# A change to a kernel

A Trainium2 kernel in raw Bass for eight cores. Each change is traced through the code before it is run; then its result is given, and at the end why.

## The inputs

From the reference program:

~~~python
kernel_name = 'mk_prb_d1_jaxref_2048_968005'
def setup_inputs(seed: int = 0):
    np.random.seed(seed)
    _w = jnp.asarray
    def _L0_attn_setup():
        import jax, jax.numpy as jnp
        import numpy as np
        HIDDEN = 2048
        INTER = 4096
        KCONV = 4096
        DT_RANK = 128
        SSM_N = 16
        B_SZ, SEQ = (2, 4096)
        key = jax.random.key(seed)
        ks = jax.random.split(key, 8)
        s = 0.02
        return {'hidden_states': jax.random.normal(ks[0], (B_SZ, SEQ, HIDDEN), jnp.float32), 'W_in': jax.random.normal(ks[1], (2 * INTER, HIDDEN), jnp.float32) * s, 'conv_w': jax.random.normal(ks[2], (INTER, KCONV), jnp.float32) * s, 'W_x': jax.random.normal(ks[3], (DT_RANK + 2 * SSM_N, INTER), jnp.float32) * s, 'W_dt': jax.random.normal(ks[4], (INTER, DT_RANK), jnp.float32) * s, 'b_dt': jax.random.normal(ks[5], (INTER,), jnp.float32) * s, 'D': jnp.ones((INTER,), jnp.float32), 'W_out': jax.random.normal(ks[6], (HIDDEN, INTER), jnp.float32) * s}
    _L0_attn_in = _L0_attn_setup()
    def _L0_ffn_setup():
        import jax, jax.numpy as jnp
        import numpy as np
        B, P = (32, 256)
        DIMS = [2048, 4096, 4096, 2048]
        key = jax.random.key(seed)
        ks = jax.random.split(key, 7)
        def lin(k, fan_out, fan_in):
            s = 1.0 / np.sqrt(fan_in)
            return jax.random.uniform(k, (fan_out, fan_in), jnp.float32, -s, s)
        return {'classifier_input': jax.random.normal(ks[0], (B, P, DIMS[0]), jnp.float32), 'W1': lin(ks[1], DIMS[1], DIMS[0]), 'b1': jax.random.uniform(ks[2], (DIMS[1],), jnp.float32, -0.02, 0.02), 'W2': lin(ks[3], DIMS[2], DIMS[1]), 'b2': jax.random.uniform(ks[4], (DIMS[2],), jnp.float32, -0.02, 0.02), 'W3': lin(ks[5], DIMS[3], DIMS[2]), 'b3': jax.random.uniform(ks[6], (DIMS[3],), jnp.float32, -0.02, 0.02)}
    _L0_ffn_in = _L0_ffn_setup()
    _d = {
        "L0_attn_hidden_states": _L0_attn_in["hidden_states"],
        "L0_attn_W_in": _L0_attn_in["W_in"],
        "L0_attn_conv_w": _L0_attn_in["conv_w"],
        "L0_attn_W_x": _L0_attn_in["W_x"],
        "L0_attn_W_dt": _L0_attn_in["W_dt"],
        "L0_attn_b_dt": _L0_attn_in["b_dt"],
        "L0_attn_D": _L0_attn_in["D"],
        "L0_attn_W_out": _L0_attn_in["W_out"],
        "L0_ffn_W1": _L0_ffn_in["W1"],
        "L0_ffn_b1": _L0_ffn_in["b1"],
        "L0_ffn_W2": _L0_ffn_in["W2"],
        "L0_ffn_b2": _L0_ffn_in["b2"],
        "L0_ffn_W3": _L0_ffn_in["W3"],
        "L0_ffn_b3": _L0_ffn_in["b3"],
    }
    _x0 = _d["L0_attn_hidden_states"]
    _d["L0_attn_hidden_states"] = jax.random.normal(jax.random.fold_in(jax.random.key(seed), 1), (1, 8192, 2048), dtype=_x0.dtype)
    del _x0
    return _d
~~~

## The kernel

This version passes the check below.

~~~python
import numpy as np
import ml_dtypes
from contextlib import ExitStack
import concourse.bass as bass
import concourse.mybir as mybir
from concourse.bass_utils import run_bass_kernel_spmd
F32 = mybir.dt.float32
F16 = mybir.dt.float16
BF16 = mybir.dt.bfloat16
AF = mybir.ActivationFunctionType
ALU = mybir.AluOpType
HID = 2048
INTER = 4096
SEQ = 8192
N_CORES = 8
TC = SEQ // N_CORES
NT = TC // 128
TH = 512
NPAIR = 16
NCH = 4
CW = 256
NRING = 7
BLK = {"11": 0, "22": 1, "12": 2, "21": 3}
FM = [
    dict(w="WX", nk=8, kind="copy", dst="X1S", src=None),
    dict(w="WZ", nk=8, kind="silu", dst="ZS", src=None),
    dict(w="W1", nk=8, kind="relu", bcol=0, dst="H1S", src=None),
    dict(w="WC", nk=16, kind="gate", dst="GS", src="X1S"),
    dict(w="W2", nk=16, kind="relu", bcol=32, dst="H2S", src="H1S"),
]
TM = [
    dict(w="WO", src="GS"),
    dict(w="W3", src="H2S"),
]
class Ctr:
    def __init__(self, name):
        self.name = name
        self.v = 0
        self.h = None
class Line:
    def __init__(self):
        self.ops = []
        self.met = {}
    def need(self, *toks):
        for t in toks:
            if t is None:
                continue
            c, v = t
            if self.met.get(c, 0) < v:
                self.met[c] = v
                self.ops.append(lambda e, c=c, v=v: e.wait_ge(c.h, v))
    def do(self, fn, c=None, n=1):
        if c is None:
            self.ops.append(fn)
            return None
        c.v += n
        self.ops.append(lambda e: fn(e).then_inc(c.h, n))
        return (c, c.v)
def build_program():
    nc = bass.Bass("TRN2", target_bir_lowering=False)
    dram = {}
    def din(name, shape, dt):
        dram[name] = nc.dram_tensor(name, shape, dt, kind="ExternalInput")
    din("X", [TC, HID], F32)
    for st in FM:
        din(st["w"], [128, NPAIR * 4 * st["nk"] * 128], F16)
    for st in TM:
        din(st["w"], [128, NCH * 4 * 16 * CW], F16)
    din("CONST", [128, 97], F32)
    din("IDH", [128, 128], BF16)
    din("BB3", [128, HID], F32)
    dram["OUT"] = nc.dram_tensor("OUT", [TC, HID], F32, kind="ExternalOutput")
    for name in ("X1S", "ZS", "H1S", "GS", "H2S"):
        dram[name] = nc.dram_tensor(name, [128, 4 * 16 * TH], BF16, kind="Internal")
    sp, pool, pe, dve, act = Line(), Line(), Line(), Line(), Line()
    ctrs = []
    def ctr(name):
        c = Ctr(name)
        ctrs.append(c)
        return c
    c_pe, c_act, c_dve, c_pool = ctr("pe"), ctr("act"), ctr("dve"), ctr("pool")
    c_wr = [ctr(f"wr{i}") for i in range(12)]
    c_wo = [ctr(f"wo{i}") for i in range(9)]
    c_xl = [ctr(f"xl{i}") for i in range(NT)]
    c_k = [ctr(f"k{i}") for i in range(2)]
    c_st = [ctr(f"st{i}") for i in range(3)]
    c_zl = [ctr(f"zl{i}") for i in range(3)]
    c_fl = [ctr(f"fl{i}") for i in range(7)]
    c_hl = [ctr(f"hl{i}") for i in range(4)]
    c_bx = [ctr(f"bx{i}") for i in range(2)]
    c_b3 = ctr("b3")
    c_res = [ctr(f"res{i}") for i in range(2)]
    c_end = [ctr(f"end{i}") for i in range(2)]
    c_rs = [ctr(f"rs{i}") for i in range(NRING)]
    with ExitStack() as ctx:
        def sb(name, cols, dt):
            return ctx.enter_context(nc.sbuf_tensor(name, [128, cols], dt))
        sF = sb("sF", 7 * 8192, BF16)
        sW = sb("sW", 9 * 4096, F16)
        sM = sb("sM", 5120, F32)
        sST = sb("sST", NT * 32, F32)
        sCN = sb("sCN", 97, F32)
        sID = sb("sID", 128, BF16)
        ps = [ctx.enter_context(nc.psum_tensor(f"ps{b}", [128, 512], F32)) for b in range(8)]
        for c in ctrs:
            c.h = ctx.enter_context(nc.semaphore(c.name))
        def f_at(slot, dt=BF16, lo=0, n=8192):
            ap = sF[:, slot * 8192 + lo:slot * 8192 + lo + n]
            return ap if dt == BF16 else ap.bitcast(dt)
        def f_f32(slot, half):
            return sF[:, slot * 8192 + half * 4096:slot * 8192 + (half + 1) * 4096].bitcast(F32)
        def e_buf(i):
            return sM[:, i * 512:(i + 1) * 512]
        def fbuf(i):
            return sM[:, 1024 + i * 512:1024 + (i + 1) * 512]
        def stg(i, q=None):
            ap = sM[:, 2048 + i * 1024:2048 + (i + 1) * 1024].bitcast(BF16)
            return ap if q is None else ap[:, q * 512:(q + 1) * 512]
        def ring(i):
            return sM[:, 1024 + i * 512:1024 + (i + 1) * 512]
        def b3_at(half):
            c0 = 1024 + NRING * 512 + half * CW
            return sM[:, c0:c0 + CW].unsqueeze(1).broadcast_to([128, 2, CW])
        def by_tiles(ap):
            return ap.rearrange("p (b i) -> p b i", b=2)
        tk_cn = act.do(lambda e: e.dma_start(sCN[:], dram["CONST"][:]), c_k[0], 16)
        tk_id = act.do(lambda e: e.dma_start(sID[:], dram["IDH"][:]), c_k[1], 16)
        def xt(j):
            if j < 6:
                return f_f32(4 + j // 2, j % 2)
            return sW[:, (j - 2) * 4096:(j - 1) * 4096].bitcast(F32)
        def xtm(j):
            return sM[:, (j % 4) * 1024:(j % 4 + 1) * 1024].bitcast(BF16)
        tk_x = {}
        tk_norm = {}
        def load_x(j):
            tk_x[j] = sp.do(lambda e: e.dma_start(xt(j), dram["X"][j * 128:(j + 1) * 128, :]),
                            c_xl[j], 16)
        pairs = [(si, p) for si in range(len(FM)) for p in range(NPAIR)]
        NG = len(pairs)
        gran = [None] * 18
        tk_wr = {}
        raw_at = {}
        def raw_base(g):
            nk = FM[pairs[g][0]]["nk"]
            return (g % 6) * 4096 if nk == 8 else ((g - 48) % 3) * 8192
        holder = [None] * 12
        next_w = [0]
        def load_ready(upto, ahead):
            while next_w[0] < min(NG, upto + 1 + ahead):
                g = next_w[0]
                n4 = 4 * FM[pairs[g][0]]["nk"] * 128
                places = range(raw_base(g) // 2048, (raw_base(g) + n4) // 2048)
                if any(holder[x] is not None and holder[x] > upto for x in places):
                    return
                load_w(g)
                for x in places:
                    holder[x] = g
                next_w[0] += 1
        def load_w(g):
            si, p = pairs[g]
            st = FM[si]
            nk = st["nk"]
            n = nk * 128
            base = raw_base(g)
            raw_at[g] = base
            g0, gn = base // 2048, 4 * n // 2048
            ci = 2 * (base // 4096)
            toks = [None, None]
            for a in ((1, 0) if g == 0 else (0, 1)):
                sp.need(*[gran[x] for x in range(g0 + a * gn // 2, g0 + (a + 1) * gn // 2)])
                c0 = (p * 4 + 2 * a) * n
                toks[a] = sp.do(
                    lambda e, a=a, c0=c0, base=base, n=n, w=st["w"]:
                    e.dma_start(sW[:, base + 2 * a * n:base + (2 * a + 2) * n],
                                dram[w][:, c0:c0 + 2 * n]),
                    c_wr[ci + a], 16)
            tk_wr[g] = toks
        def w_at(g, m):
            n = FM[pairs[g][0]]["nk"] * 128
            if m in (3, 7, 6, 4):
                c0 = raw_at[g] + {3: 0, 7: 1, 6: 2, 4: 3}[m] * n
            else:
                c0 = 24576 + (g % 2) * 6144 + {5: 0, 2: 1, 1: 2}[m] * 2048
            return c0, n
        tk_w = {}
        def w_op(line, c, out, a, b, sub):
            return line.do(lambda e: e.tensor_tensor(out, a, b, ALU.subtract if sub else ALU.add), c)
        def w_sum(g, m):
            c0, n = w_at(g, m)
            raw = [sW[:, raw_at[g] + i * n:raw_at[g] + (i + 1) * n] for i in range(4)]
            out = sW[:, c0:c0 + n]
            a, b, sub = {5: (0, 1, False), 2: (2, 3, False), 1: (0, 3, False),
                         6: (2, 0, True), 7: (1, 3, True)}[m]
            dve.need(tk_wr[g][0] if m == 5 else None, tk_wr[g][1] if m != 5 else None)
            if m in (5, 2, 1):
                dve.need(gran[c0 // 2048])
            else:
                dve.need(tk_w[(g, {6: 2, 7: 5}[m])], tk_w[(g, 1)])
            tk_w[(g, m)] = w_op(dve, c_dve, out, raw[a], raw[b], sub)
        form = {}
        form_tok = {}
        rawblk = {}
        def f_sum(si, m, out, a, b, sub, dt, nchunk, n, toks):
            got = []
            w = n // nchunk
            for i in range(nchunk):
                dve.need(*toks)
                o, x, y = (v[:, i * w:(i + 1) * w] for v in (out, a, b))
                got.append(w_op(dve, c_dve, o, x, y, sub))
            form[(si, m)] = out
            form_tok[(si, m)] = got
        tk_pe = {}
        def product(key, si, m, bank, g, extra):
            st = FM[si]
            nk = st["nk"]
            c0, _ = w_at(g, m)
            rhs = form[(si, m)]
            ftok = form_tok[(si, m)]
            per = nk // len(ftok)
            if m in (3, 4):
                pe.need(tk_wr[g][0 if m == 3 else 1])
            else:
                pe.need(tk_w[(g, m)])
            pe.need(*extra)
            first = m in (5, 2, 1)
            for k in range(nk):
                if k % per == 0:
                    pe.need(ftok[k // per])
                last = k == nk - 1
                def mm(e, k=k, st0=(first and k == 0), last=last):
                    return e.matmul(ps[bank][:], sW[:, c0 + k * 128:c0 + (k + 1) * 128],
                                    rhs[:, k * TH:(k + 1) * TH], start=st0, stop=last,
                                    skip_group_check=True)
                tk = pe.do(mm, c_pe if last else None)
            tk_pe[key] = tk
        for j in range(NT):
            load_x(j)
        load_ready(-1, 4)
        tk_rstd, tk_evac, bank_tok = {}, {}, {}
        EVB = [4, 5, 6, 7]
        evac_of = {}
        ev_n = [0]
        def stats_dve(j):
            sbase = j * 32
            dve.need(tk_x[j])
            for q in range(4):
                t = dve.do(lambda e, q=q: e.bn_stats(sST[:, sbase + q * 6:sbase + q * 6 + 6],
                                                     xt(j)[:, q * 512:(q + 1) * 512]), c_dve)
            dve.need(t)
            return dve.do(lambda e: e.bn_aggr(sST[:, sbase + 24:sbase + 26],
                                              sST[:, sbase:sbase + 24]), c_dve)
        def rstd_act(j, tok):
            sbase = j * 32
            act.need(tok, tk_cn)
            t = act.do(lambda e: e.activation(sST[:, sbase + 26:sbase + 27], sST[:, sbase + 25:sbase + 26],
                                              AF.Ln, bias=sCN[:, 96:97], scale=1.0), c_act)
            act.need(t)
            tk_rstd[j] = act.do(lambda e: e.activation(sST[:, sbase + 27:sbase + 28],
                                                       sST[:, sbase + 26:sbase + 27],
                                                       AF.Exp, bias=0.0, scale=-0.5), c_act)
        def norm(j, line, c):
            sbase = j * 32
            line.need(tk_rstd[j], tk_x[j])
            if j >= 4:
                line.need(tk_tr[j - 4])
            tk_norm[j] = line.do(lambda e: e.tensor_scalar(
                xtm(j), xt(j), sST[:, sbase + 24:sbase + 25], sST[:, sbase + 27:sbase + 28],
                ALU.subtract, ALU.mult), c)
        def norm_halves(j):
            sbase = j * 32
            for q in (1, 0):
                dve.need(tk_rstd[j], tk_x[j], tk_tr[j - 4])
                tk_norm[j] = dve.do(lambda e, q=q: e.tensor_scalar(
                    xtm(j)[:, q * 1024:(q + 1) * 1024], xt(j)[:, q * 1024:(q + 1) * 1024],
                    sST[:, sbase + 24:sbase + 25], sST[:, sbase + 27:sbase + 28],
                    ALU.subtract, ALU.mult), c_dve)
                tk_half[(j, q)] = tk_norm[j]
        def negmean_dve(j):
            sbase = j * 32
            dve.need(tok_a[j])
            tk_neg[j] = dve.do(lambda e: e.tensor_scalar(
                sST[:, sbase + 29:sbase + 30], sST[:, sbase + 24:sbase + 25], -1.0, None, ALU.mult), c_dve)
        def nmr_act(j):
            sbase = j * 32
            act.need(tk_rstd[j], tk_neg[j])
            tk_nmr[j] = act.do(lambda e: e.activation(
                sST[:, sbase + 28:sbase + 29], sST[:, sbase + 29:sbase + 30], AF.Copy, bias=0.0,
                scale=sST[:, sbase + 27:sbase + 28]), c_act)
        def norm_act(j):
            sbase = j * 32
            act.need(tk_nmr[j], tk_x[j])
            if j >= 4:
                act.need(tk_tr[j - 4])
            tk_norm[j] = act.do(lambda e: e.activation(
                xtm(j), xt(j), AF.Identity, bias=sST[:, sbase + 28:sbase + 29],
                scale=sST[:, sbase + 27:sbase + 28]), c_act)
        tok_a = {}
        tk_nmr = {}
        tk_neg = {}
        tk_half = {}
        tk_tr = {}
        tr_tok = {}
        def transposes(j):
            pe.need(tk_id)
            for q in ((0, 1) if j < 4 else (1, 0)):
                pe.need(tk_half.get((j, q), tk_norm[j]))
                b = EVB[ev_n[0] % 4]
                pe.need(bank_tok.get(b))
                view = ps[b][:].bitcast(BF16)
                for kk in range(8):
                    k = q * 8 + kk
                    tok = pe.do(lambda e, k=k, kk=kk, view=view: e.transpose(
                        view[:, kk * 128:(kk + 1) * 128],
                        xtm(j)[:, k * 128:(k + 1) * 128], sID[:]), c_pe if kk == 7 else None)
                tr_tok[(j, q)] = (b, tok)
                ev_n[0] += 1
            tk_tr[j] = tok
        XN = {"22": (0, 0), "11": (0, 4096), "12": (2, 0), "21": (2, 4096)}
        def evac_tr(j, q, line):
            b, tok = tr_tok[(j, q)]
            blk = f"{q + 1}{j // 4 + 1}"
            s, lo = XN[blk]
            dst = f_at(s, F16, lo, 4096).rearrange("p (k t) -> p k t", k=8)[:, :, (j % 4) * 128:(j % 4 + 1) * 128]
            src = ps[b][:].bitcast(BF16).rearrange("p (k t) -> p k t", k=8)
            if line is dve:
                dve.need(tok)
                t = dve.do(lambda e: e.tensor_copy(dst, src), c_dve)
            else:
                act.need(tok)
                t = act.do(lambda e: e.activation(dst, src, AF.Copy, bias=0.0, scale=1.0), c_act)
            bank_tok[b] = evac_of[(j, q)] = t
            tk_evac.setdefault(blk, []).append(t)
        xn = {b: f_at(s, F16, lo, 4096) for b, (s, lo) in XN.items()}
        OUT1, OUT3, OUT4 = f_at(3, F16, 0, 4096), f_at(1, F16, 0, 4096), f_at(1, F16, 4096, 4096)
        def by_tile(ap, t):
            return ap.rearrange("p (k t) -> p k t", k=8)[:, :, t * 128:(t + 1) * 128]
        def tile_form(m, t):
            out, a, b, sub = {1: (OUT1, "11", "22", False), 3: (OUT3, "12", "22", True)}[m]
            dve.need(evac_of[(t, 0)] if m == 1 else evac_of[(t + 4, 0)], evac_of[(t + 4, 1)])
            tok = w_op(dve, c_dve, by_tile(out, t), by_tile(xn[a], t), by_tile(xn[b], t), sub)
            form[(0, m)], form_tok[(0, m)] = out, [tok]
        def S(j):
            tok_a[j] = stats_dve(j)
        def N(j):
            norm(j, dve, c_dve)
        def N_act(j):
            nmr_act(j)
            norm_act(j)
        def R(j):
            rstd_act(j, tok_a[j])
        def E(j, q, line=act):
            evac_tr(j, q, line)
        S(0)
        R(0)
        S(1)
        R(1)
        N(0)
        transposes(0)
        S(2)
        negmean_dve(2)
        N(1)
        transposes(1)
        E(0, 0)
        E(0, 1)
        R(2)
        N_act(2)
        transposes(2)
        S(3)
        R(3)
        E(1, 0)
        E(1, 1)
        S(4)
        negmean_dve(4)
        N(3)
        transposes(3)
        R(4)
        N_act(4)
        S(5)
        E(2, 0)
        E(2, 1)
        transposes(4)
        R(5)
        E(3, 0)
        E(3, 1)
        S(6)
        negmean_dve(6)
        N(5)
        transposes(5)
        R(6)
        N_act(6)
        S(7)
        E(4, 1)
        R(7)
        E(4, 0)
        transposes(6)
        E(5, 1)
        w_sum(0, 2)
        E(5, 0, dve)
        norm_halves(7)
        transposes(7)
        E(6, 1)
        E(7, 1)
        gran[8] = gran[9] = tk_norm[6]
        gran[10] = gran[11] = tk_norm[7]
        load_ready(-1, 5)
        w_sum(0, 5)
        E(6, 0, dve)
        for si in range(3):
            form[(si, 2)], form_tok[(si, 2)] = xn["11"], [tk_evac["11"][-1]]
            form[(si, 5)], form_tok[(si, 5)] = xn["22"], [tk_evac["22"][-1]]
        w_sum(1, 2)
        w_sum(1, 5)
        E(7, 0, dve)
        for t in range(4):
            tile_form(1, t)
        w_sum(0, 1)
        product((0, 2), 0, 2, 1, 0, [])
        product((0, 5), 0, 5, 0, 0, [])
        product((1, 2), 0, 2, 4, 1, [bank_tok[4]])
        product((1, 5), 0, 5, 3, 1, [])
        for t in range(4):
            tile_form(3, t)
        def early_forms():
            f_sum(0, 4, OUT4, xn["21"], xn["11"], True, F16, 2, 4096, [tk_evac["21"][-1], tk_evac["11"][-1]])
        def late_forms():
            f_sum(0, 6, xn["12"], xn["12"], xn["11"], False, F16, 2, 4096,
                  [form_tok[(0, 3)][-1], tk_evac["12"][-1]])
            f_sum(0, 7, xn["21"], xn["21"], xn["22"], False, F16, 2, 4096, [form_tok[(0, 4)][-1]])
            for si in (1, 2):
                for m in (1, 3, 4, 6, 7):
                    form[(si, m)], form_tok[(si, m)] = form[(0, m)], form_tok[(0, m)]
        tk_xc = {}
        def x_copy(j):
            rows = slice(j * 128, (j + 1) * 128)
            tk_xc[j] = act.do(lambda e: e.dma_start(dram["OUT"][rows, :], dram["X"][rows, :]), c_bx[j % 2], 16)
        tk_s2, tk_d, tk_e, tk_c22, tk_c11 = {}, {}, {}, {}, {}
        tk_o = {}
        tk_store = {}
        tk_z = {}
        stored = {}
        bank_a, bank_b, bank_c = {}, {}, {}
        def banks(g):
            s = g % 2
            return 3 * s, 3 * s + 1, 3 * s + 2
        def snap_b(g):
            _, b, _ = banks(g)
            act.need(tk_pe[(g, 2)], tk_c11.get(g - 2), tk_o.get((g - 2, "11")), tk_c22.get(g - 2))
            tk_s2[g] = act.do(lambda e: e.activation(e_buf(g % 2), ps[b][:], AF.Copy, bias=0.0, scale=1.0), c_act)
        def make_d(g):
            a, _, _ = banks(g)
            dve.need(tk_s2[g], tk_pe[(g, 5)])
            tk_d[g] = dve.do(lambda e: e.tensor_tensor(e_buf(g % 2), ps[a][:], e_buf(g % 2), ALU.add), c_dve)
        def make_e(g):
            _, _, c = banks(g)
            dve.need(tk_d[g], tk_pe[(g, 1)])
            tk_e[g] = dve.do(lambda e: e.tensor_tensor(e_buf(g % 2), ps[c][:], e_buf(g % 2), ALU.subtract), c_dve)
        def bias_of(st, p, half):
            col = st["bcol"] + half * 16 + p
            return sCN[:, col:col + 1]
        def d_of(p, half):
            return sCN[:, 64 + half * 16 + p:65 + half * 16 + p]
        def free_stage(line, g):
            line.need(tk_store.get(g - 3))
        def emit_final(g, blk, src, tok):
            si, p = pairs[g]
            st = FM[si]
            half = int(blk[0]) - 1
            dst = stg(g % 3, BLK[blk])
            kind = st["kind"]
            if kind == "gate":
                dve.need(tok, tk_z[g])
                tk_o[(g, blk)] = dve.do(lambda e: e.scalar_tensor_tensor(
                    dst, src, d_of(p, half), dst, ALU.mult, ALU.mult), c_dve)
                return
            act.need(tok)
            free_stage(act, g)
            if kind == "copy":
                fn = lambda e: e.activation(dst, src, AF.Copy, bias=0.0, scale=1.0)
            elif kind == "silu":
                fn = lambda e: e.activation(dst, src, AF.Silu, bias=0.0, scale=1.0)
            else:
                fn = lambda e: e.activation(dst, src, AF.Relu, bias=bias_of(st, p, half), scale=1.0)
            tk_o[(g, blk)] = act.do(fn, c_act)
        def close(g, m):
            a, b, _ = banks(g)
            si, p = pairs[g]
            direct = FM[si]["kind"] == "copy"
            blk = "22" if m == 6 else "11"
            bank = a if m == 6 else b
            dve.need(tk_pe[(g, m)], tk_e[g])
            if direct:
                free_stage(dve, g)
                out = stg(g % 3, BLK[blk])
            elif m == 6:
                dve.need(tk_o.get((g - 2, "22")))
                out = fbuf(g % 2)
            else:
                out = e_buf(g % 2)
            t = dve.do(lambda e: e.tensor_tensor(out, ps[bank][:], e_buf(g % 2), ALU.add), c_dve)
            (tk_c22 if m == 6 else tk_c11)[g] = t
            if direct:
                tk_o[(g, blk)] = t
            else:
                emit_final(g, blk, out, t)
        def store_pair(g):
            si, p = pairs[g]
            d = dram[FM[si]["dst"]][:, :].rearrange("p (b k t) -> p b k t", b=4, k=16)[:, :, p, :]
            pool.need(*[tk_o[(g, b)] for b in BLK])
            tk_store[g] = pool.do(
                lambda e: e.dma_start(d, stg(g % 3).rearrange("p (b t) -> p b t", b=4)), c_st[g % 3], 16)
            stored[FM[si]["dst"]] = [tk_store[x] for x in range(max(0, g - 2), g + 1)]
        def load_z(g):
            si, p = pairs[g]
            s = dram["ZS"][:, :].rearrange("p (b k t) -> p b k t", b=4, k=16)[:, :, p, :]
            pool.need(tk_store.get(g - 3), *stored["ZS"])
            tk_z[g] = pool.do(
                lambda e: e.dma_start(stg(g % 3).rearrange("p (b t) -> p b t", b=4), s), c_zl[g % 3], 16)
        SLOT = {3: {5: 4, 2: 5, 1: 0, 6: 6, 7: 3, 3: 1, 4: 2}}
        def follow(cur):
            return {5: cur[5], 2: cur[2], 1: cur[1], 6: cur[3], 7: cur[4], 3: cur[6], 4: cur[7]}
        for s in (4, 5, 6):
            SLOT[s] = follow(SLOT[s - 1])
        SRC = {3: "X1S", 4: "H1S", 5: "GS", 6: "H2S"}
        LAND = {"22": 5, "11": 2, "12": 6, "21": 7}
        tk_raw = {}
        def load_blk(s, blk, toks, q=pool):
            slot = SLOT[s][LAND[blk]]
            c = c_fl[slot] if q is pool else c_hl[BLK[blk]]
            q.need(*toks)
            q.need(*stored[SRC[s]])
            o = BLK[blk] * 8192
            tk_raw[(s, blk)] = q.do(lambda e: e.dma_start(f_at(slot), dram[SRC[s]][:, o:o + 8192]),
                                       c, 16)
        def new_forms(s, m, toks=()):
            def at(x):
                return f_at(SLOT[s][LAND[x]])
            if m in (5, 2):
                blk = {5: "22", 2: "11"}[m]
                form[(s, m)], form_tok[(s, m)] = at(blk), [tk_raw[(s, blk)]]
                return
            a, b, sub = {1: ("11", "22", False), 3: ("12", "22", True), 4: ("21", "11", True),
                         6: ("12", "11", False), 7: ("21", "22", False)}[m]
            need = [tk_raw[(s, a)], tk_raw[(s, b)], *toks]
            if m == 6:
                need.append(form_tok[(s, 3)][-1])
            if m == 7:
                need.append(form_tok[(s, 4)][-1])
            f_sum(s, m, f_at(SLOT[s][m]), at(a), at(b), sub, BF16, 4, 8192, need)
        def phase_a(g, between=None):
            si, _ = pairs[g]
            a, b, c = banks(g)
            if g > 1:
                product((g, 5), si, 5, a, g, [tk_c22.get(g - 2)])
                product((g, 2), si, 2, b, g, [tk_c11.get(g - 2), tk_s2.get(g - 2)])
            if between is not None:
                phase_c(between)
            product((g, 1), si, 1, c, g, [tk_e.get(g - 2)])
            n = FM[si]["nk"] * 128
            for m in (5, 2, 1):
                gran[w_at(g, m)[0] // 2048] = tk_pe[(g, m)]
        def phase_b(g):
            si, _ = pairs[g]
            a, b, _ = banks(g)
            product((g, 3), si, 3, a, g, [tk_d[g]])
            product((g, 4), si, 4, b, g, [tk_s2[g]])
        def phase_c(g):
            si, _ = pairs[g]
            a, b, _ = banks(g)
            product((g, 6), si, 6, a, g, [tk_o[(g, "12")]])
            product((g, 7), si, 7, b, g, [tk_o[(g, "21")]])
            n4 = 4 * FM[si]["nk"] * 128
            for x in range(raw_at[g] // 2048, (raw_at[g] + n4) // 2048):
                gran[x] = tk_pe[(g, 7)]
        def is_last(g):
            return g + 1 == NG or pairs[g + 1][0] != pairs[g][0]
        out_first = {}
        for g in range(NG):
            si, p = pairs[g]
            st = FM[si]
            kind = st["kind"]
            s_next = si + 1
            first = p == 0 and si >= 3
            if first:
                phase_a(g, between=g - 1)
                snap_b(g)
                if si == 3:
                    new_forms(si, 3, [tk_pe[(g - 1, 4)]])
                w_sum(g + 1, 5)
                w_sum(g + 1, 2)
                make_d(g)
                close(g - 1, 6)
                if si != 3:
                    new_forms(si, 3, [tk_pe[(g - 1, 6)]])
                close(g - 1, 7)
                new_forms(si, 4, [tk_pe[(g - 1, 7)]])
                make_e(g)
                w_sum(g + 1, 1)
                w_sum(g, 6)
                w_sum(g, 7)
                new_forms(si, 6)
            else:
                if g == 1:
                    pe.need(*[bank_tok[x] for x in EVB])
                phase_a(g)
                if g > 0:
                    phase_c(g - 1)
                snap_b(g)
                if 0 < g < NG - 1:
                    w_sum(g + 1, 5)
                    w_sum(g + 1, 2)
                make_d(g)
                if g == 0:
                    early_forms()
                if g + 1 < NG:
                    w_sum(g + 1, 1)
                make_e(g)
                w_sum(g, 6)
                w_sum(g, 7)
                if g == 0:
                    late_forms()
                if g > 0:
                    close(g - 1, 6)
                    close(g - 1, 7)
            phase_b(g)
            a, b, _ = banks(g)
            emit_final(g, "12", ps[a][:], tk_pe[(g, 3)])
            emit_final(g, "21", ps[b][:], tk_pe[(g, 4)])
            if first:
                new_forms(si, 7)
            load_ready(g - 1, 6)
            last = is_last(g)
            tail = last and si >= 2
            if tail and si >= 3:
                load_blk(s_next, "22", [tk_pe[(g, 5)]])
                load_blk(s_next, "11", [tk_pe[(g, 2)]])
            if tail and si == 2:
                load_blk(s_next, "21", [tk_pe[(g, 1)]])
            if g > 0:
                store_pair(g - 1)
            if tail and si >= 3:
                load_blk(s_next, "12", [tk_pe[(g, 3)]])
                load_blk(s_next, "21", [tk_pe[(g, 4)]])
            if si == 2 and p == 8:
                bg = [tk_norm[j] for j in range(6)]
                load_blk(3, "22", bg)
                load_blk(3, "11", bg)
                load_blk(3, "12", bg)
            if g % 4 == 3 and g < 4 * NT:
                x_copy(g // 4)
            if g + 1 < NG and FM[pairs[g + 1][0]]["kind"] == "gate":
                load_z(g + 1)
            if tail:
                new_forms(s_next, 5)
                new_forms(s_next, 2)
                if g + 1 < NG:
                    new_forms(s_next, 1, [tk_pe[(g, 1)]] if si >= 3 else [tk_pe[(g, 5)], tk_pe[(g, 2)]])
        L = NG - 1
        def slot_toks(i):
            return [gran[2 * i], gran[2 * i + 1]]
        base_of = {g: raw_at[g] // 4096 for g in (L - 2, L - 1, L)}
        order = [base_of[L - 2], base_of[L - 2] + 1, base_of[L - 1], base_of[L - 1] + 1, 6, 7, 8]
        late = [base_of[L], base_of[L] + 1]
        wslot = {}
        wtok = {}
        wfree = {}
        def o_at(i):
            return sW[:, i * 4096:(i + 1) * 4096]
        def o_load(si, c, key, slot):
            a, b = int(key[0]) - 1, int(key[1]) - 1
            c0 = ((c * 2 + a) * 2 + b) * 4096
            sp.need(*wfree[slot])
            wslot[(si, c, key)] = slot
            wtok[(si, c, key)] = sp.do(
                lambda e: e.dma_start(o_at(slot), dram[TM[si]["w"]][:, c0:c0 + 4096]), c_wo[slot], 16)
        def o_sum(si, c, m, slot=None):
            x, y, sub = {5: ("11", "12", False), 2: ("21", "22", False), 1: ("11", "22", False),
                         6: ("21", "11", True), 7: ("12", "22", True)}[m]
            ax, ay = o_at(wslot[(si, c, x)]), o_at(wslot[(si, c, y)])
            toks = [wtok[(si, c, x)], wtok[(si, c, y)]]
            if slot is None:
                slot = wslot[(si, c, x)]
                toks += [wtok[(si, c, {6: 2, 7: 5}[m])][-1], wtok[(si, c, 1)][-1]]
            else:
                toks += wfree[slot]
            out = o_at(slot)
            wslot[(si, c, m)] = slot
            got = []
            for i in range(2):
                dve.need(*toks)
                got.append(w_op(dve, c_dve, out[:, i * 2048:(i + 1) * 2048], ax[:, i * 2048:(i + 1) * 2048],
                                ay[:, i * 2048:(i + 1) * 2048], sub))
            wtok[(si, c, m)] = got
        a_l, b_l, c_l = banks(L)
        a_k, b_k, c_k = banks(L - 1)
        OB = {"A": [6, 7], "B": [a_k, b_k], "C": [c_k, c_l]}
        ob_tok = {6: [], 7: [], a_k: [tk_c22[L - 1]], b_k: [tk_c11[L - 1]], c_k: [tk_e[L - 1]], c_l: [tk_e[L]]}
        e_start = []
        def o_product(si, c, m, extra):
            s = 5 + si
            bs = OB[{5: "A", 3: "A", 6: "A", 2: "B", 4: "B", 7: "B", 1: "C"}[m]]
            key = {3: "11", 4: "22"}.get(m, m)
            w = o_at(wslot[(si, c, key)])
            wt = wtok[(si, c, key)]
            wts = wt if isinstance(wt, list) else [wt]
            lhs = form[(s, m)]
            ftok = form_tok[(s, m)]
            per = 16 // len(ftok)
            wper = 16 // len(wts)
            for u in range(2):
                pe.need(*extra(u))
                for tp in (2 * u, 2 * u + 1):
                    lo = (tp % 2) * CW
                    for k in range(16):
                        if tp == 0 and k % per == 0:
                            pe.need(ftok[k // per])
                        if tp == 0 and k % wper == 0:
                            pe.need(wts[k // wper])
                        last = k == 15
                        start = m in (5, 2, 1) and k == 0 and tp % 2 == 0
                        def mm(e, tp=tp, k=k, start=start, last=last, bank=bs[u], lo=lo):
                            return e.matmul(ps[bank][:, lo:lo + CW],
                                            lhs[:, k * TH + tp * 128:k * TH + (tp + 1) * 128],
                                            w[:, k * CW:(k + 1) * CW], start=start, stop=last,
                                            skip_group_check=True)
                        t = pe.do(mm, c_pe if last and tp % 2 == 1 else None)
                tk_pe[("o", si, c, m, u)] = t
            wfree[wslot[(si, c, key)]] = [t]
        ot = {}
        items = [(si, c, m, u) for si in range(2) for c in range(NCH) for m in (3, 4, 6, 7) for u in range(2)]
        tk_ro, tk_rst = {}, {}
        def place(name, si, c, m, u):
            ih, th = {3: (0, 1), 4: (1, 0), 6: (1, 1), 7: (0, 0)}[m]
            r0 = th * 512 + u * 256
            c0 = ih * 1024 + c * CW
            return dram[name][r0:r0 + 256, c0:c0 + CW].rearrange("(b p) i -> p b i", b=2)
        def is_end(n):
            return len(items) - 2 <= n < len(items)
        tk_res = {}
        def res_load(n):
            si, c, m, u = items[n]
            sp.need(tk_rst[n - 32], tk_rst[n - NRING])
            src = place("OUT", si, c, m, u)
            tk_res[n] = sp.do(lambda e: e.dma_start(by_tiles(ring(n % NRING)), src), c_res[u], 16)
        def r_store(n):
            si, c, m, u = items[n]
            i = n % NRING
            if is_end(n):
                sp.need(tk_ro[n])
                dst = place("OUT", si, c, m, u)
                tk_rst[n] = sp.do(lambda e: e.dma_start(dst, by_tiles(ring(i))), c_end[u], 16)
                return
            pool.need(tk_ro[n], tk_rst.get(n - 32))
            if n == 0:
                pool.need(tk_xc[6], tk_xc[7])
            dst = place("OUT", si, c, m, u)
            tk_rst[n] = pool.do(lambda e: e.dma_start(dst, ring(i).rearrange("p (b i) -> p b i", b=2),
                                                      accum_op=ALU.add), c_rs[i], 16)
        def o_snap(si, c, u):
            act.need(tk_pe[("o", si, c, 2, u)], ot.get(("c11", u)))
            if (si, c) == (0, 0):
                act.need(*e_start)
            ot[("s2", u)] = act.do(lambda e: e.activation(e_buf(u), ps[OB["B"][u]][:], AF.Copy,
                                                          bias=0.0, scale=1.0), c_act)
        def o_d(si, c, u):
            dve.need(ot[("s2", u)], tk_pe[("o", si, c, 5, u)])
            ot[("d", u)] = dve.do(lambda e: e.tensor_tensor(e_buf(u), ps[OB["A"][u]][:], e_buf(u), ALU.add), c_dve)
        def o_e(si, c, u):
            dve.need(ot[("d", u)], tk_pe[("o", si, c, 1, u)])
            ot[("e", u)] = dve.do(lambda e: e.tensor_tensor(e_buf(u), ps[OB["C"][u]][:], e_buf(u),
                                                            ALU.subtract), c_dve)
        def ring_free(line, n):
            if n < NRING:
                line.need(*e_start, *[tk_store[x] for x in (L, L - 1, L - 2)])
            else:
                line.need(tk_rst[n - NRING])
        b3_used = []
        tk_b3 = {}
        def b3_load(c):
            sp.need(*(b3_used[-1:] or [*e_start, *[tk_store[x] for x in (L, L - 1, L - 2)]]))
            c0 = 1024 + NRING * 512
            src = dram["BB3"][:, :].rearrange("p (h n i) -> p h n i", h=2, n=NCH)[:, :, c, :]
            tk_b3[c] = sp.do(lambda e: e.dma_start(sM[:, c0:c0 + 2 * CW].rearrange("p (h i) -> p h i", h=2), src),
                             c_b3, 16)
        def o_close(n):
            si, c, m, u = items[n]
            r = ring(n % NRING)
            bank = ps[OB["A" if m in (3, 6) else "B"][u]][:]
            tok = tk_pe[("o", si, c, m, u)]
            half = {3: 0, 4: 1, 6: 1, 7: 0}[m]
            if m in (3, 4) and si == 0:
                act.need(tok)
                ring_free(act, n)
                tk_ro[n] = act.do(lambda e: e.activation(r, bank, AF.Copy, bias=0.0, scale=1.0), c_act)
                return
            if m in (3, 4):
                dve.need(tok, tk_b3[c])
                ring_free(dve, n)
                tk_ro[n] = dve.do(lambda e: e.tensor_tensor(by_tiles(r), by_tiles(bank), b3_at(half), ALU.add), c_dve)
                return
            base, bt = e_buf(u), ot[("e", u)]
            if si == 1:
                if m == 6:
                    ring_free(dve, n)
                base = r if m == 6 else e_buf(u)
                dve.need(ot[("e", u)], tk_b3[c], ot.get(("c22", u)) if m == 7 else None)
                bt = dve.do(lambda e, base=base: e.tensor_tensor(by_tiles(base), by_tiles(e_buf(u)), b3_at(half), ALU.add), c_dve)
                b3_used.append(bt)
                if is_end(n):
                    dve.need(bt, tk_res[n])
                    bt = dve.do(lambda e: e.tensor_tensor(r, r, e_buf(u), ALU.add), c_dve)
                    base = r
            dve.need(tok, bt)
            ring_free(dve, n)
            tk_ro[n] = dve.do(lambda e: e.tensor_tensor(r, bank, base, ALU.add), c_dve)
            ot[({6: "c22", 7: "c11"}[m], u)] = tk_ro[n]
        for i in range(9):
            wfree[i] = [t for t in slot_toks(i) if t is not None]
        def o_prepare(si, c, slots, then=lambda key: None):
            for key, s in zip(("11", "12", "21", "22"), slots[:4]):
                o_load(si, c, key, s)
                then(key)
            return slots[4:7]
        chunks = [(si, c) for si in range(2) for c in range(NCH)]
        sum_slots = {}
        def refresh(slots):
            for s in slots:
                wfree[s] = [t for t in slot_toks(s) if t is not None]
        refresh(order)
        sum_slots[0] = o_prepare(0, 0, order)
        o_sum(0, 0, 5, sum_slots[0][0])
        new_forms(5, 1, [tk_pe[(L, 1)]])
        o_sum(0, 0, 2, sum_slots[0][1])
        o_sum(0, 0, 1, sum_slots[0][2])
        def finish_pairs():
            phase_c(L)
            close(L, 6)
            new_forms(5, 3, [tk_pe[(L, 6)]])
            close(L, 7)
            store_pair(L)
            refresh(late)
            e_start.extend(t for g in (L - 1, L) for t in (tk_c22[g], tk_c11[g], tk_o[(g, "22")], tk_o[(g, "11")]))
        def phase_oa(x):
            si, c = chunks[x]
            def free_of(which, key):
                return lambda u: ob_tok[OB[which][u]] if x == 0 else [ot[(key, u)]]
            o_product(si, c, 5, free_of("A", "c22"))
            o_product(si, c, 2, free_of("B", "c11"))
            if x == 0:
                finish_pairs()
            o_product(si, c, 1, free_of("C", "e"))
        def close_items(x, which):
            for i in which:
                if is_end(8 * x + i + 2):
                    res_load(8 * x + i + 2)
                o_close(8 * x + i)
                r_store(8 * x + i)
        for x, (si, c) in enumerate(chunks):
            s = 5 + si
            n0 = 8 * x
            phase_oa(x)
            if si == 1:
                b3_load(c)
            for u in range(2):
                o_snap(si, c, u)
                o_d(si, c, u)
            if x == 0:
                new_forms(5, 4, [tk_pe[(L, 7)]])
            for u in range(2):
                o_e(si, c, u)
            if c == 0:
                new_forms(s, 6)
            o_sum(si, c, 6)
            o_product(si, c, 3, lambda u: [ot[("d", u)]])
            o_product(si, c, 4, lambda u: [ot[("s2", u)]])
            nxt = x + 1 < len(chunks)
            switch = c == NCH - 1 and si == 0
            if nxt:
                mine = [wslot[(si, c, k)] for k in (5, 2, 1, "11", "22")]
                if x == 0:
                    spare = late
                slots = spare + mine
                after = {}
                if switch:
                    after = {"12": ("22", 5), "21": ("11", 2)}
                sum_slots[x + 1] = o_prepare(*chunks[x + 1], slots, lambda key: [
                    load_blk(6, blk, [tk_pe[("o", si, c, m, 1)]], sp) for blk, m in [after[key]]] if key in after else None)
                if switch:
                    load_blk(6, "12", [tk_pe[("o", si, c, 3, 1)]], sp)
                    load_blk(6, "21", [tk_pe[("o", si, c, 4, 1)]], sp)
            if c == 0:
                close_items(x, (0, 1))
                o_sum(si, c, 7)
                new_forms(s, 7)
                close_items(x, (2, 3))
            else:
                o_sum(si, c, 7)
                close_items(x, (0, 1, 2, 3))
            if switch:
                new_forms(6, 5)
                new_forms(6, 2)
                new_forms(6, 1, [tk_pe[("o", si, c, 1, 1)]])
            if nxt:
                o_sum(*chunks[x + 1], 5, sum_slots[x + 1][0])
            o_product(si, c, 6, lambda u: [tk_ro[n0 + u]])
            o_product(si, c, 7, lambda u: [tk_ro[n0 + 2 + u]])
            spare = [wslot[(si, c, 6)], wslot[(si, c, 7)]]
            close_items(x, (4, 5))
            if nxt:
                o_sum(*chunks[x + 1], 2, sum_slots[x + 1][1])
            close_items(x, (6, 7))
            if switch:
                new_forms(6, 3, [tk_pe[("o", si, c, 6, 1)]])
            if nxt:
                o_sum(*chunks[x + 1], 1, sum_slots[x + 1][2])
            if switch:
                new_forms(6, 4, [tk_pe[("o", si, c, 7, 1)]])
        for n in range(len(items) - NRING, len(items)):
            (sp if is_end(n) else pool).need(tk_rst[n])
        block = ctx.enter_context(nc.Block())
        @block.sync
        def _(e):
            for fn in sp.ops:
                fn(e)
        @block.gpsimd
        def _(e):
            for fn in pool.ops:
                fn(e)
        @block.tensor
        def _(e):
            for fn in pe.ops:
                fn(e)
        @block.vector
        def _(e):
            for fn in dve.ops:
                fn(e)
        @block.scalar
        def _(e):
            for fn in act.ops:
                fn(e)
    return nc
def _stage_pairs(W, nk):
    return np.ascontiguousarray(
        W.reshape(2, 16, 128, 2, nk, 128).transpose(5, 1, 0, 3, 4, 2).reshape(128, 16 * 4 * nk * 128)
    ).astype(np.float16)
def _stage_chunks(W):
    return np.ascontiguousarray(
        W.reshape(2, NCH, CW, 2, 16, 128).transpose(5, 1, 0, 3, 4, 2).reshape(128, NCH * 4 * 16 * CW)
    ).astype(np.float16)
def kernel(**inputs):
    X = np.asarray(inputs["L0_attn_hidden_states"], np.float32).reshape(SEQ, HID)
    W_in = np.asarray(inputs["L0_attn_W_in"], np.float32)
    conv_w = np.asarray(inputs["L0_attn_conv_w"], np.float32)
    W_out = np.asarray(inputs["L0_attn_W_out"], np.float32)
    D = np.asarray(inputs["L0_attn_D"], np.float32)
    W1 = np.asarray(inputs["L0_ffn_W1"], np.float32)
    b1 = np.asarray(inputs["L0_ffn_b1"], np.float32)
    W2 = np.asarray(inputs["L0_ffn_W2"], np.float32)
    b2 = np.asarray(inputs["L0_ffn_b2"], np.float32)
    W3 = np.asarray(inputs["L0_ffn_W3"], np.float32)
    b3 = np.asarray(inputs["L0_ffn_b3"], np.float32)
    _unused = (inputs["L0_attn_W_x"], inputs["L0_attn_W_dt"],
               inputs["L0_attn_b_dt"])
    del _unused
    consts = np.zeros((128, 97), np.float32)
    consts[:, 96] = 1e-5
    consts[:, 0:32] = b1.reshape(32, 128).T
    consts[:, 32:64] = b2.reshape(32, 128).T
    consts[:, 64:96] = D.reshape(32, 128).T
    shared = {
        "WX": _stage_pairs(W_in[:INTER], 8), "WZ": _stage_pairs(W_in[INTER:], 8),
        "W1": _stage_pairs(W1, 8), "WC": _stage_pairs(conv_w, 16), "W2": _stage_pairs(W2, 16),
        "WO": _stage_chunks(W_out), "W3": _stage_chunks(W3),
        "CONST": consts, "IDH": np.eye(128, dtype=np.float32).astype(ml_dtypes.bfloat16),
        "BB3": np.ascontiguousarray(np.broadcast_to(b3, (128, HID))),
    }
    nc = build_program()
    in_maps = []
    for c in range(N_CORES):
        in_maps.append({"X": np.ascontiguousarray(X[c * TC:(c + 1) * TC]), **shared})
    res = run_bass_kernel_spmd(nc, in_maps, core_ids=list(range(N_CORES)))
    out = np.concatenate([np.asarray(r["OUT"]) for r in res.results], axis=0)
    return out.reshape(1, SEQ, HID).astype(np.float32)
~~~

## The check

Each version is built for the chip and then run in the instruction-level simulator with its race detector on. The run must end, and the outputs must be finite and agree with the reference within bounds. A version can fail by a data race, a semaphore race, a deadlock, NaN or inf, wrong values, a read of memory that it has not written, or a refusal by the build. The simulator fills memory that was never written with NaN and refuses most reads of bytes that still belong to an earlier tile.

## Change 1, to the kernel above

~~~diff
--- before.py
+++ after.py
@@ -238,9 +238,9 @@
             load_x(j)
         load_ready(-1, 4)
         tk_rstd, tk_evac, bank_tok = {}, {}, {}
-        EVB = [4, 5, 6, 7]
+        TRB = {(0, 0): 0, (0, 1): 1, (1, 0): 2, (1, 1): 3, (2, 0): 4, (2, 1): 5, (3, 0): 6, (3, 1): 7,
+               (4, 1): 0, (5, 1): 1, (7, 1): 2, (4, 0): 3, (6, 1): 4, (5, 0): 5, (6, 0): 6, (7, 0): 7}
         evac_of = {}
-        ev_n = [0]
         def stats_dve(j):
             sbase = j * 32
             dve.need(tk_x[j])
@@ -301,11 +301,11 @@
         tk_half = {}
         tk_tr = {}
         tr_tok = {}
-        def transposes(j):
+        def transposes(j, qs=None):
             pe.need(tk_id)
-            for q in ((0, 1) if j < 4 else (1, 0)):
+            for q in qs or ((0, 1) if j < 4 else (1, 0)):
                 pe.need(tk_half.get((j, q), tk_norm[j]))
-                b = EVB[ev_n[0] % 4]
+                b = TRB[(j, q)]
                 pe.need(bank_tok.get(b))
                 view = ps[b][:].bitcast(BF16)
                 for kk in range(8):
@@ -314,7 +314,6 @@
                         view[:, kk * 128:(kk + 1) * 128],
                         xtm(j)[:, k * 128:(k + 1) * 128], sID[:]), c_pe if kk == 7 else None)
                 tr_tok[(j, q)] = (b, tok)
-                ev_n[0] += 1
             tk_tr[j] = tok
         XN = {"22": (0, 0), "11": (0, 4096), "12": (2, 0), "21": (2, 4096)}
         def evac_tr(j, q, line):
@@ -367,62 +366,65 @@
         N_act(2)
         transposes(2)
         S(3)
+        E(1, 0)
         R(3)
-        E(1, 0)
+        norm(3, pool, c_pool)
         E(1, 1)
+        E(2, 0)
         S(4)
         negmean_dve(4)
-        N(3)
-        transposes(3)
         R(4)
         N_act(4)
+        transposes(4)
         S(5)
-        E(2, 0)
-        E(2, 1)
-        transposes(4)
+        negmean_dve(5)
         R(5)
-        E(3, 0)
-        E(3, 1)
+        N_act(5)
         S(6)
         negmean_dve(6)
-        N(5)
-        transposes(5)
         R(6)
         N_act(6)
+        E(2, 1, dve)
+        transposes(3)
+        transposes(5)
         S(7)
+        E(3, 0, dve)
+        R(7)
         E(4, 1)
-        R(7)
-        E(4, 0)
+        E(5, 1)
+        norm_halves(7)
+        w_sum(0, 2)
         transposes(6)
-        E(5, 1)
-        w_sum(0, 2)
-        E(5, 0, dve)
-        norm_halves(7)
-        transposes(7)
         E(6, 1)
+        transposes(7, (1,))
         E(7, 1)
         gran[8] = gran[9] = tk_norm[6]
         gran[10] = gran[11] = tk_norm[7]
         load_ready(-1, 5)
         w_sum(0, 5)
-        E(6, 0, dve)
-        for si in range(3):
-            form[(si, 2)], form_tok[(si, 2)] = xn["11"], [tk_evac["11"][-1]]
-            form[(si, 5)], form_tok[(si, 5)] = xn["22"], [tk_evac["22"][-1]]
         w_sum(1, 2)
         w_sum(1, 5)
-        E(7, 0, dve)
         for t in range(4):
             tile_form(1, t)
         w_sum(0, 1)
-        product((0, 2), 0, 2, 1, 0, [])
-        product((0, 5), 0, 5, 0, 0, [])
+        E(3, 1)
+        E(4, 0)
+        E(5, 0)
+        for si in range(3):
+            form[(si, 2)], form_tok[(si, 2)] = xn["11"], [evac_of[(3, 0)]]
+            form[(si, 5)], form_tok[(si, 5)] = xn["22"], [tk_evac["22"][-1]]
+        product((0, 2), 0, 2, 1, 0, [bank_tok[1], *tk_evac["11"]])
+        transposes(7, (0,))
+        E(6, 0, dve)
+        E(7, 0, dve)
+        product((0, 5), 0, 5, 0, 0, [bank_tok[0]])
         product((1, 2), 0, 2, 4, 1, [bank_tok[4]])
-        product((1, 5), 0, 5, 3, 1, [])
+        product((1, 5), 0, 5, 3, 1, [bank_tok[3]])
+        pe.need(*[bank_tok[x] for x in (2, 5, 6, 7)])
         for t in range(4):
             tile_form(3, t)
         def early_forms():
-            f_sum(0, 4, OUT4, xn["21"], xn["11"], True, F16, 2, 4096, [tk_evac["21"][-1], tk_evac["11"][-1]])
+            f_sum(0, 4, OUT4, xn["21"], xn["11"], True, F16, 2, 4096, [*tk_evac["21"], *tk_evac["11"]])
         def late_forms():
             f_sum(0, 6, xn["12"], xn["12"], xn["11"], False, F16, 2, 4096,
                   [form_tok[(0, 3)][-1], tk_evac["12"][-1]])
@@ -600,8 +602,6 @@
                 w_sum(g, 7)
                 new_forms(si, 6)
             else:
-                if g == 1:
-                    pe.need(*[bank_tok[x] for x in EVB])
                 phase_a(g)
                 if g > 0:
                     phase_c(g - 1)
~~~

### Trace

1. Hunks in order.
 - `EVB`/`ev_n` give way to `TRB`, a fixed PSUM bank per (j, q).
 - `transposes(j, qs=None)` takes an optional q list and reads `TRB`; the `ev_n` increment goes.
 - The prologue is reordered. `norm(3, pool, c_pool)` is new. Tile 5 moves from a DVE norm to `negmean_dve(5)`/`N_act(5)`. Tile 3 is transposed after tile 4. Several evacuations change engine. `transposes(7, ...)` is split around product (0,2).
 - `form_tok` for m=2 becomes `evac_of[(3, 0)]`. The early products (0,2), (0,5) and (1,5) get extra waits, (1,2) keeps its wait on bank 4, and `pe.need` on banks 2, 5, 6, 7 follows.
 - `early_forms` waits on the full lists of "21" and "11".
 - The g == 1 wait on `EVB` is removed.

2. Per-line order after the change.
 - DVE: S0, S1, N0, S2, neg2, N1, S3, S4, neg4, S5, neg5, S6, neg6, E21, S7, E30, halves7, w(0,2), w(0,5), w(1,2), w(1,5), four form-1 tiles, w(0,1), E60, E70, four form-3 tiles.
 - ACT: R0, R1, E00, E01, R2, N2, E10, R3, E11, E20, R4, N4, R5, N5, R6, N6, R7, E41, E51, E61, E71, E31, E40, E50, then snaps.
 - PE: T0, T1, T2, T4, T3, T5, T6, T7(q1), P(0,2), T7(q0), P(0,5), P(1,2), P(1,5).
 - Pool: norm 3.

3. Does any second use of a bank start before its first evacuation? Each bank is used twice:
 - bank 0: (0,0) then (4,1), waiting on E00.
 - bank 1: (0,1) then (5,1), on E01.
 - bank 2: (1,0) then (7,1), on E10.
 - bank 3: (1,1) then (4,0), on E11.
 - bank 4: (2,0) then (6,1), on E20.
 - bank 5: (2,1) then (5,0), on E21 from DVE.
 - bank 6: (3,0) then (6,0), on E30 from DVE.
 - bank 7: (3,1) then (7,0), on E31.

 `pe.need(bank_tok.get(b))` is silent if the token does not exist yet, so emission order decides. E11 precedes `transposes(4)`. E21 directly precedes `transposes(3)` and `transposes(5)`. E30 and E20 precede `transposes(6)`. E31 precedes `transposes(7, (0,))`. All eight tokens exist in time.

4. Do the products collide with an evacuation?
 - P(0,2) writes bank 1; `bank_tok[1]` is by then E51, and it is passed.
 - P(0,5) writes bank 0 and waits on E41.
 - P(1,2) writes bank 4 and waits on E61.
 - P(1,5) writes bank 3 and waits on E40.
 - Product (0,1) in `phase_a(0)` writes bank 2 and product (1,1) bank 5. Both follow `pe.need(*[bank_tok[x] for x in (2, 5, 6, 7)])`, whose tokens are E71, E50, E60, E70.

 The removed g == 1 wait covered old banks 4 to 7; these waits cover all eight banks earlier on the same line.

5. T7(q0) runs after P(0,2) has accumulated in bank 1. Could it clear that bank's bits before m=4 adds there? The Trainium skill's PSUM page says the clearing covers only the bank holding the output (by quadrant). T7(q0) writes bank 7, so bank 1 keeps its bits. Each of m=5, 2, 1 still starts with `start=True`, so bits left by transposes do not matter.

6. Input forms for PE. Block "11" is (0,0), (1,0), (2,0) on ACT and (3,0) on DVE. Beside the one token `evac_of[(3, 0)]`, P(0,2), the first PE reader, has `*tk_evac["11"]`, four tokens, in its extra list. Later PE readers of `xn["11"]` follow on the same line. Block "22" is E41, E51, E61, E71, all on ACT, so the last count covers the rest.

7. Forms on DVE.
 - Form 1 tile t waits on `evac_of[(t, 0)]` and `evac_of[(t + 4, 1)]`, all emitted by then.
 - Form 3 tile t waits on (t+4,0) and (t+4,1). E40 and E50 are ACT, E60 and E70 DVE, all emitted earlier.
 - Form 4 reads "21" (E01, E11, E31 on ACT, E21 on DVE) and "11"; its tokens are now both whole lists.
 - Form 6 overwrites "12" in place. DVE already waited for E40 and E50 in the form-3 tiles. The `form_tok[(0, 3)]` token orders the earlier read.
 - Form 7 overwrites "21" after the form-4 token; its "22" reads were ordered by tile forms.

8. Pool norm. `norm(3, pool, c_pool)` reads xt(3) and sST columns 24 and 27 and writes `xtm(3)`. All are SBUF with fp32 pointer scalars and a bf16 output, and no PSUM is touched. `R(3)` is emitted first, so `tk_rstd[3]` exists. The mean is ordered through it, since the Ln waited on `tok_a[3]`. T3 waits on `tk_norm[3]`, which is c_pool ≥ 1. No other increment feeds `c_pool`.

9. xtm reuse. N4 needs `tk_tr[0]`, N5 `tk_tr[1]`, N6 `tk_tr[2]`, halves7 `tk_tr[3]`. Each is set before the call, although T3 is now issued after T4. The DVE overwrite of the Pool-written buffer follows T3, which followed Pool. `N_act(5)` needs `tk_neg[5]`, produced by the new `negmean_dve(5)` after S5; columns 28 and 29 of that tile have no other user.

10. T7(q0) now reads sM 3072..3583 after P(0,2). What writes there next? `snap_b(0)` waits only for P(0,2) but writes `e_buf(0)`, columns 0..511, which is xtm(4), transposed earlier. xtm(7) is stg(1). Its first writes wait on product (1,3) or later, behind T7(q0) on PE, whose matmuls complete in program order by the skill's tensor-engine page. stg(0) is xtm(6), read before P(0,2). No overlap is left.

11. Raw inputs. xt(6) is granules 8 and 9. `gran[8]` is `tk_norm[6]`, and the g=4 load waits on it; N6 also follows S6 through neg6. xt(7) is granules 10 and 11. `tk_norm[7]` is the q=0 half, the last of the two on DVE. The phase-3 loads into slots 4 to 6 wait on `tk_norm[0..5]`, now on DVE, ACT and Pool counters; each norm follows its own statistics. w(0,2) writes at 26624, away from xt(7) at 20480..24575.

12. Is there a wait cycle?
 - E21 on DVE needs T2, which needs N2; its statistics lie earlier on DVE.
 - S7 follows E21 and R7 needs S7; N4, N5 and N6 sit before R7 on ACT and need only earlier DVE work and T0 to T2.
 - T3 needs Pool, which needs R3. E30 needs T3; T6 needs E30.
 - halves7 needs R7 and T3. T7(q1) needs halves7 and E10. E71 needs T7(q1), and E31, behind E71, needs only T3.
 - P(0,2) needs w(0,2), E51 and E30. T7(q0) needs E31.
 - The form-1 tiles need up to E71, which does not depend on P(0,2). E60 needs T6; E70 needs T7(q0). P(0,5) needs w(0,5) and E71.

 Every edge points back to work already reachable, so the graph is acyclic.

13. Python details: `qs or (...)` yields (1,) or (0,) as intended, and all sixteen keys are in `TRB`. `tk_half` has (7,1) and (7,0). No reference to `EVB` or `ev_n` remains in the new lines. Space does not change.

14. Weighing: no fault was found. The riskiest new access is P(0,2) reading "11", written by two engines, and it is closed by `[bank_tok[1], *tk_evac["11"]]`. The next is T7(q0) behind P(0,2), closed by its own bank 7 and PE order. The small remainder is the Pool `tensor_scalar` with two pointer scalars, which the skill does not explicitly list. The forecast is a pass.

Verdict before the run: it passes the check (chance of passing: 91 in 100).

### Result

The version passed the check. It also gave the right result on a Trainium2 chip.

## Why change 1 passed

A near version failed with a data race:

~~~text
PsumBankConflict: PSUM bank conflict (core 0): DVE READ(ps6) and the earlier PE WRITE(ps6) both use PSUM bank 6, partitions 0-31, and nothing orders them: the earlier instruction is PE instruction #112 and engine DVE is only synchronized with PE instructions through #80.
Prior Instruction I-930 :  PE Matmult out=[dt.bfloat16@ps6_set+896:[[1024, 128], [1, 128]]] in=[dt.bfloat16@sID_set:[[128, 128], [1, 128]], dt.bfloat16@sM_set+4992:[[10240, 128], [1, 128]]] start_tensor_calc=True stop_tensor_calc=True is_transpose=True tile_size=(128, 128) tile_position=(0, 0)  update:S[pe]++1
[cut]
~~~

From that version to this one:

~~~diff
--- before.py
+++ after.py
@@ -302,7 +302,7 @@
         tk_tr = {}
         tr_tok = {}
-        def transposes(j):
+        def transposes(j, qs=None):
             pe.need(tk_id)
-            for q in ((0, 1) if j < 4 else (1, 0)):
+            for q in qs or ((0, 1) if j < 4 else (1, 0)):
                 pe.need(tk_half.get((j, q), tk_norm[j]))
                 b = TRB[(j, q)]
@@ -389,17 +389,17 @@
         transposes(5)
         S(7)
-        w_sum(0, 2)
+        E(3, 0, dve)
         R(7)
         E(4, 1)
         E(5, 1)
         norm_halves(7)
+        w_sum(0, 2)
         transposes(6)
         E(6, 1)
-        transposes(7)
+        transposes(7, (1,))
         E(7, 1)
         gran[8] = gran[9] = tk_norm[6]
         gran[10] = gran[11] = tk_norm[7]
         load_ready(-1, 5)
-        E(3, 0, dve)
         w_sum(0, 5)
         w_sum(1, 2)
@@ -411,10 +411,11 @@
         E(4, 0)
         E(5, 0)
-        E(6, 0, dve)
-        E(7, 0, dve)
         for si in range(3):
             form[(si, 2)], form_tok[(si, 2)] = xn["11"], [evac_of[(3, 0)]]
             form[(si, 5)], form_tok[(si, 5)] = xn["22"], [tk_evac["22"][-1]]
         product((0, 2), 0, 2, 1, 0, [bank_tok[1], *tk_evac["11"]])
+        transposes(7, (0,))
+        E(6, 0, dve)
+        E(7, 0, dve)
         product((0, 5), 0, 5, 0, 0, [bank_tok[0]])
         product((1, 2), 0, 2, 4, 1, [bank_tok[4]])
~~~

The break could most easily come in `pe.need(bank_tok.get(b))`. It is evaluated while the program is emitted, and `need` skips `None`, so a bank's second user waits only if the first evacuation was already emitted. (6,0) reuses bank 6 from (3,0). `E(3, 0, dve)` now stands before `transposes(6)` and sets `bank_tok[6]`.

In the near version it stood after `transposes(7)`, so PE took no wait for bank 6. The message fits exactly. Offset 896 is kk=7, and 4992 = 4096 + 896 lies in xtm(6), so the writer is the last transpose of (6,0). At 16 transposes per tile in the order 0, 1, 2, 4, 3, 5, 6 it is PE #112. DVE was synchronized only through #80, the end of tile 3, which matches `norm_halves(7)` waiting on `tk_tr[3]`. DVE's late read of (3,0) and that write were unordered.

Bank 7 likely had the same gap between `E(3, 1)` and (7,0) in the near version; the message does not name it. Here `transposes(7, (0,))` comes after `E(3, 1)`. The late copies `E(6, 0, dve)` and `E(7, 0, dve)` follow their transposes and precede the wait on banks 2, 5, 6, 7.

The rule that a missing token yields no wait comes from the code. That two engines must not touch one bank and quadrant at once comes from the PSUM page and the message.

The trace in hindsight. The forecast was right. Step 3 decided it: it noticed that a missing token is silent and checked emission order, placing E30 before `transposes(6)` and E31 before `transposes(7, (0,))`. It did not place E10 before `transposes(7, (1,))`, but the code does. Step 4 correctly covers the products' banks. Step 14 names P(0,2)'s read of "11" as the riskiest access, while the near version broke at bank 6, already closed in step 3. The doubt about the Pool `tensor_scalar` with two pointer scalars is settled for this kernel by the simulator pass and by the separate chip run.

To carry over. When evacuations and bank-reusing transposes are reordered in a generator that looks up wait tokens at emission, check for every second use of a PSUM bank that the first use's evacuation is emitted earlier, since a missing token silently gives no wait.
